# Layer 0 source-row gathers: a second column of each odd edge chunk after the first moved from the Pool queue to row fetches issued by the Scalar engine

A Trainium2 kernel in raw Bass, reviewed for correctness before it was run.

## The reference

~~~python
import numpy as np
import jax
import jax.numpy as jnp
def _softmax(x, axis=-1):
    return jax.nn.softmax(x, axis=axis)
def _gelu(x):
    return jax.nn.gelu(x, approximate=True)
def _silu(x):
    return jax.nn.silu(x)
def _sigmoid(x):
    return jax.nn.sigmoid(x)
def _layernorm(x, axis=-1, eps=1e-05):
    m = jnp.mean(x, axis=axis, keepdims=True)
    v = jnp.var(x, axis=axis, keepdims=True)
    return (x - m) / jnp.sqrt(v + eps)
def _scatter_add(tgt, idx, src, axis=0):
    return tgt.at[idx].add(src)
def _segment_sum(src, seg, n):
    return jax.ops.segment_sum(src, seg, n)
kernel_name = 'mk_gnn_resnorm_d2_gnn_r8_15daa0'
def setup_inputs(seed: int=0):
    np.random.seed(seed)
    _w = jnp.asarray
    def _rec_inputs():
        import jax
        import jax.numpy as jnp
        _gk = jax.random.key(seed)
        x = -0.0002117 + 1 * jax.random.normal(jax.random.fold_in(_gk, 1), (12500, 256), jnp.float32)
        src = jax.random.randint(jax.random.fold_in(_gk, 2), (200000,), 0, 12500, jnp.int32)
        dst = jax.random.randint(jax.random.fold_in(_gk, 3), (200000,), 0, 12500, jnp.int32)
        _o = jnp.argsort(dst, stable=True)
        src = src[_o]
        dst = dst[_o]
        edge_weight = jax.random.uniform(jax.random.fold_in(_gk, 12), (200000,), jnp.float32, 0.0, 0.999998)
        return (x, src, dst, edge_weight)
    x, src, dst, edge_weight = _rec_inputs()
    def _L0_gnn_setup():
        import jax, jax.numpy as jnp
        import numpy as np
        N, D_DIM, K, R = (12500, 256, 4, 16)
        E_RAND = 200000
        ETA, LAM, C = (0.5, 0.1, 0.5)
        key = jax.random.key(seed)
        k1, k2, k3, k4 = jax.random.split(key, 4)
        Z = jax.random.normal(k1, (N, D_DIM), jnp.float32)
        U = jax.random.normal(k2, (K, D_DIM, R), jnp.float32) / np.float32(np.sqrt(D_DIM))
        Dmat = jax.random.normal(k3, (D_DIM, D_DIM), jnp.float32) / np.float32(np.sqrt(D_DIM))
        head_w = jnp.ones((K,), jnp.float32) / K
        rnd = jax.random.randint(k4, (2, E_RAND), 0, N)
        loops = jnp.stack([jnp.arange(N), jnp.arange(N)])
        edge_index = jnp.concatenate([rnd, loops], axis=1)
        return {'Z': Z, 'U': U, 'Dmat': Dmat, 'head_w': head_w, 'edge_index': edge_index}
    _L0_gnn_all = _L0_gnn_setup()
    _L0_gnn_in = {k: v for k, v in _L0_gnn_all.items() if k in ('U', 'Dmat', 'head_w')}
    del _L0_gnn_all
    def _L1_gnn_setup():
        import jax, jax.numpy as jnp
        import numpy as np
        N = 12500
        E = 37500
        D = 256
        def _mean_aggregate(x, edge_index, num_nodes):
            src, dst = (edge_index[0], edge_index[1])
            msgs = x[src]
            summed = jax.ops.segment_sum(msgs, dst, num_segments=num_nodes)
            counts = jax.ops.segment_sum(jnp.ones((edge_index.shape[1],), x.dtype), dst, num_segments=num_nodes)
            return summed / jnp.maximum(counts, 1.0)[:, None]
        key = jax.random.key(seed)
        k1, k2, k3, k4, k5, k6 = jax.random.split(key, 6)
        x = jax.random.normal(k1, (N, D), dtype=jnp.float32)
        edge_index = jax.random.randint(k2, (2, E), 0, N, dtype=jnp.int64)
        edge_weight = jax.random.uniform(k3, (E,), dtype=jnp.float32)
        lim = 1.0 / np.sqrt(D)
        W_l = jax.random.uniform(k4, (D, D), dtype=jnp.float32, minval=-lim, maxval=lim)
        b_l = jax.random.uniform(k5, (D,), dtype=jnp.float32, minval=-lim, maxval=lim)
        W_r = jax.random.uniform(k6, (D, D), dtype=jnp.float32, minval=-lim, maxval=lim)
        return {'x': x, 'edge_index': edge_index, 'edge_weight': edge_weight, 'W_l': W_l, 'b_l': b_l, 'W_r': W_r}
    _L1_gnn_all = _L1_gnn_setup()
    _L1_gnn_in = {k: v for k, v in _L1_gnn_all.items() if k in ('W_l', 'b_l', 'W_r')}
    del _L1_gnn_all
    return {'x': x, 'src': src, 'dst': dst, 'edge_weight': edge_weight, 'L0_gnn_U': _L0_gnn_in['U'], 'L0_gnn_Dmat': _L0_gnn_in['Dmat'], 'L0_gnn_head_w': _L0_gnn_in['head_w'], 'L1_gnn_W_l': _L1_gnn_in['W_l'], 'L1_gnn_b_l': _L1_gnn_in['b_l'], 'L1_gnn_W_r': _L1_gnn_in['W_r']}
def reference(x, src, dst, edge_weight, L0_gnn_U, L0_gnn_Dmat, L0_gnn_head_w, L1_gnn_W_l, L1_gnn_b_l, L1_gnn_W_r):
    import jax
    import jax.numpy as jnp
    def _L0_gnn_ref(Z, U, Dmat, head_w, edge_index):
        import jax, jax.numpy as jnp
        import numpy as np
        N, D_DIM, K, R = (12500, 256, 4, 16)
        E_RAND = 200000
        ETA, LAM, C = (0.5, 0.1, 0.5)
        src, dst = (edge_index[0], edge_index[1])
        scale = np.float32(np.sqrt(R))
        ZU = jnp.einsum('nd,kdr->knr', Z, U)
        zs = ZU[:, src, :]
        zd = ZU[:, dst, :]
        logits = (zs * zd).sum(-1) / scale
        seg_max = jax.vmap(lambda l: jax.ops.segment_max(l, dst, num_segments=N))(logits)
        exp_l = jnp.exp(logits - seg_max[:, dst])
        seg_sum = jax.vmap(lambda e: jax.ops.segment_sum(e, dst, num_segments=N))(exp_l)
        alpha = exp_l / (seg_sum[:, dst] + 1e-16)
        weighted = alpha[..., None] * zs
        agg = jax.vmap(lambda w_: jax.ops.segment_sum(w_, dst, num_segments=N))(weighted)
        w = jax.nn.softmax(head_w)
        ssa = jnp.einsum('k,knr,kdr->nd', w, agg, U)
        Z_half = (1.0 - C) * Z + C * ssa
        DZ = Z_half @ Dmat.T
        residual = Z_half - DZ @ Dmat
        grad_step = Z_half + ETA * (residual @ Dmat)
        return jax.nn.relu(grad_step - ETA * LAM)
    def _L1_gnn_ref(x, edge_index, edge_weight, W_l, b_l, W_r):
        import jax, jax.numpy as jnp
        import numpy as np
        N = 12500
        E = 37500
        D = 256
        def _mean_aggregate(x, edge_index, num_nodes):
            src, dst = (edge_index[0], edge_index[1])
            msgs = x[src]
            summed = jax.ops.segment_sum(msgs, dst, num_segments=num_nodes)
            counts = jax.ops.segment_sum(jnp.ones((edge_index.shape[1],), x.dtype), dst, num_segments=num_nodes)
            return summed / jnp.maximum(counts, 1.0)[:, None]
        h = x
        agg = _mean_aggregate(x, edge_index, x.shape[0])
        out = agg @ W_l.T + b_l
        out = out + x @ W_r.T
        out = jax.nn.relu(out)
        return out + h
    edge_index = jnp.stack([src, dst])
    x = _layernorm(x + _L0_gnn_ref(x, L0_gnn_U, L0_gnn_Dmat, L0_gnn_head_w, edge_index), axis=-1)
    x = _layernorm(x + _L1_gnn_ref(x, edge_index, edge_weight, L1_gnn_W_l, L1_gnn_b_l, L1_gnn_W_r), axis=-1)
    return x
_drawn_inputs = setup_inputs
def setup_inputs(seed=0):
    import zlib
    import numpy as np
    out = dict(_drawn_inputs(seed))
    spreads = {'L0_gnn_head_w': (0.25, 0.6)}
    factors = {'L0_gnn_U': 3.195, 'L1_gnn_b_l': 4.6}
    for name, (base, spread) in spreads.items():
        noise = np.random.default_rng([zlib.crc32(name.encode()), seed]).standard_normal(out[name].shape)
        drawn = base * np.exp(spread * noise) if base else spread * noise
        out[name] = jnp.asarray(drawn.astype(out[name].dtype))
    for name, factor in factors.items():
        out[name] = (out[name] * factor).astype(out[name].dtype)
    return out
~~~

## The kernel before

This version passed the check below.

Parts that the change does not touch are left out, as marked.

~~~python
from contextlib import ExitStack
import concourse.bass as bass
from concourse import mybir
P = 128
ALU = mybir.AluOpType
ACT = mybir.ActivationFunctionType
AX_X = mybir.AxisListType.X
F32 = mybir.dt.float32
I32 = mybir.dt.int32
U32 = mybir.dt.uint32
ETA, LAM = 0.5, 0.1
STEP = ETA * LAM
MIX = 0.5
LOWEST = -1.0e38
OUT_OF_RANGE = float(1 << 20)
BF16 = mybir.dt.bfloat16
def wait(engine, semaphore, count):
    if not isinstance(count, int) or count > 0:
        engine.wait_ge(semaphore, count)
def rounds(engine, n, body):
    body(0)
    with engine.Fori(1, n) as i:
        body(i)
def gnn_kernel(nc, x, src, dst, U, Dmat, head_w, W_l, b_l, W_r, out):
    N, D = x.shape
    E, = src.shape
    H, _, R = U.shape
    F = H * R
    KD = D // P
    NB = -(-N // P)
    GB = 7
    NG = NB // GB
    GN = GB * P
    NQ = -(-GB // 2)
    PAIRS = [range(2 * q, min(2 * q + 2, GB)) for q in range(NQ)]
    BY_DVE = 1
    NP = NB * P
    TAIL = N - (NB - 1) * P
    C = 34
    NCH = 46
    COLS = C * NCH
    EP = COLS * P
    ELAST = E - COLS * (P - 1)
    ROW = F + 2 * H
    FW = 64
    NF = E // FW
    FP = 125
    FQ = NF // FP
    S1 = 3
    CA = 24
    GC = 4
    NGC = -(-C // GC)
    LOOK = S1 * C
    RB = 16
    U8 = mybir.dt.uint8
    NZ = 4
    NX = 4
    assert FP * FQ == NF and FQ * FW <= C * F and CA % GC == 0 and NGC % 2 == 1 and C % GC == 2 and NG * GB == NB and NG % NX == 2 and NCH % S1 == 1 and NCH % 2 == 0 and NG < NCH // S1 and 0 < ELAST <= COLS and NF * FW == E
    assert E <= EP and D == 2 * P
    zu_rows = nc.dram_tensor("zu_rows", (NP, F), F32, kind="Internal").ap()
    z_at_start = nc.dram_tensor("z_at_start", (EP + NP, F), F32, kind="Internal").ap()
    rows0 = nc.dram_tensor("rows0", (EP, ROW), F32, kind="Internal").ap()
    x1 = nc.dram_tensor("x1", (NP, D), F32, kind="Internal").ap()
    rows1 = nc.dram_tensor("rows1", (EP, D), F32, kind="Internal").ap()
    own = [nc.dram_tensor(f"own{k}", (NP, D), F32, kind="Internal").ap() for k in range(2)]
    with ExitStack() as ctx:
        def sb(name, shape, dt=F32):
            return ctx.enter_context(nc.sbuf_tensor("sb_" + name, shape, dt))
        def bank(name, n=1):
            return ctx.enter_context(nc.psum_tensor("ps_" + name, [P, n * 512], F32))
        def sem(name):
            return ctx.enter_context(nc.semaphore(name))
        def sems(name, n):
            return [sem(f"{name}{i}") for i in range(n)]
        big = sb("big", [P, S1 * C * D])
        slot1 = [big[:, s * C * D:(s + 1) * C * D].rearrange("p (c f) -> p c f", f=D) for s in range(S1)]
        at = [0]
        def in_big(words):
            at[0] += words
            assert at[0] <= S1 * C * D
            return big[:, at[0] - words:at[0]]
        regA = in_big(4 * C * F)
        dst_i = regA[:, 2 * C * F:2 * C * F + COLS + 2].bitcast(I32)
        zero = regA[:, C * F:2 * C * F]
        zs = [regA[:, s * C * F:(s + 1) * C * F].rearrange("p (c f) -> p c f", f=F) for s in range(2)]
        zd = [regA[:, (2 + s) * C * F:(3 + s) * C * F].rearrange("p (c f) -> p c f", f=F) for s in range(2)]
        zu = in_big(NB * F).rearrange("p (b f) -> p b f", f=F)
# ... lines 88 to 135 left out
        M = sb("M", [P, KD, D])
        G = sb("G", [F, D])
        WT = sb("WT", [P, 2, KD, D])
        bias = sb("bias", [1, D])
        hw = sb("hw", [F, 3, H])
        hws = sb("hws", [F, 4])
        digit = sb("digit", [FP, 2, FQ], I32)
        below = sb("below", [P, P])
        ones = sb("ones", [P, P])
# ... lines 145 to 147 left out
        frow = sb("frow", [P, NB])
        frow_i = sb("frow_i", [P, NB], I32)
        first = sb("first", [P, NB + 1])
        degree = sb("degree", [P, NB])
        filled = sb("filled", [P, NB])
        inv = sb("inv", [P, NB])
        tmpn = sb("tmpn", [P, NB])
        last_i = sb("last_i", [P, NB + 2 * GB], I32)
        scat_i = sb("scat_i", [P, NB], I32)
        endf = sb("endf", [P, 4])
        end_i = sb("end_i", [P, 1], I32)
        keep_all = sb("keep_all", [P, 1])
        idx = [sb(f"idx{s}", [P, C], I32) for s in range(S1)]
        row_bytes = [sb(f"row_bytes{k}", [P, n], I32) for k, n in ((0, NCH // 2), (1, NCH // S1))]
        stage = sb("stage", [1, 2, P], I32)
        zx = sb("zx", [P, F])
        nidx = [sb(f"nidx{s}", [P, GB], I32) for s in range(2)]
        zcar0 = sb("zcar0", [P, F])
        scar = sb("scar", [P, F + H])
        logit = sb("logit", [P, H, C])
        keepc = sb("keepc", [P, C])
        mx = [sb(f"mx{s}", [P, H, C + 1]) for s in range(2)]
        ex_sb = sb("ex_sb", [P, H, C])
        rec = sb("rec", [P, GB, H])
        stats = [sb(f"stats{s}", [P, GB, 6]) for s in range(2)]
        mv = [sb(f"mv{s}", [P, GB, 2]) for s in range(2)]
        rstd = [sb(f"rstd{s}", [P, GB]) for s in range(2)]
        shiftm = [sb(f"shiftm{s}", [P, GB]) for s in range(2)]
        got = scratch[:, 0:D]
        T0 = bank("T0")
        O0 = bank("O0")
        E0 = bank("E0")
        V0 = bank("V0", 5)
        T = [T0[:, :], E0[:, :]]
        O = [O0[:, :], V0[:, 0:512]]
        B = [V0[:, 512:1024], V0[:, 1024:1536]]
        Q = [V0[:, 1536:2048], V0[:, 2048:2560]]
# ... lines 185 to 192 left out
        def sums_at(j):
            at = (j // GC) % 2 * GC * D + j % GC * D if j < (NGC - 1) * GC else 2 * GC * D + j % GC * D
            return V0[:, at:at + D]
        car = E0[:, 0:D]
# ... lines 197 to 204 left out
        hot_made = sem("hot_made"); hist_made = sem("hist_made"); hist_scanned = sem("hist_scanned")
        rows_counted = sem("rows_counted"); row_step = sem("row_step"); rows_known = sem("rows_known")
        found_rows = sems("found_rows", 2)
        first_known = sem("first_known"); next_made = sem("next_made"); nodes_known = sem("nodes_known"); z_scattered = sem("z_scattered")
        zcar_loaded = sem("zcar_loaded")
        w_pe = sem("w_pe"); w_dve = sem("w_dve"); w_exp = sem("w_exp")
        idx_ready = sems("idx_ready", 2); zs_gathered = sems("zs_gathered", 2)
        zd_loaded = sems("zd_loaded", 2); zd_used = sems("zd_used", 2)
        zd_filled = sem("zd_filled"); zcar_saved = sem("zcar_saved"); product_done = sem("product_done")
        kneg_done = sem("kneg_done"); kp_copied = sem("kp_copied"); mcar_done = sem("mcar_done"); max_done = sem("max_done")
        diff_done = sem("diff_done"); exp_done = sem("exp_done"); exp_sb_done = sem("exp_sb_done"); weights_read = sem("weights_read"); max_stored = sem("max_stored")
        restart_added = sem("restart_added"); weighted = sem("weighted")
        sums_done = sems("sums_done", 2); scar_saved = sem("scar_saved"); rows0_stored = sems("rows0_stored", 2)
        mend_pe = sem("mend_pe"); mend_dve = sem("mend_dve"); mend_act = sem("mend_act"); mend_dma = sem("mend_dma")
        zd_begun = sem("zd_begun"); head_made = sem("head_made"); sums_begun = sem("sums_begun")
        bg_loaded = sems("bg_loaded", 2); bg_turned = sems("bg_turned", 2); bg_copied = sems("bg_copied", 2)
        bg_made = sems("bg_made", 2); bg_out = sems("bg_out", 2); bg_done = sems("bg_done", 2)
        bg_stored = sems("bg_stored", 2)
        def slot_sems(name):
            return [sems(f"{name}{layer}_", 2) for layer in range(2)]
        n_gathered = slot_sems("n_gathered"); n_loaded = [sems(f"n_loaded{layer}_", NX) for layer in range(2)]; n_stored = slot_sems("n_stored")
        agg_step = sem("agg_step"); own_added = sem("own_added"); n_idx = sems("n_idx", 2); n_scaled = sem("n_scaled"); n_turned = sems("n_turned", 2)
        n_copied = sems("n_copied", 2); n_made = sems("n_made", 2); n_taken = sems("n_taken", 2)
        n_summed = sems("n_summed", 2); n_stats = sems("n_stats", 2); n_mv = sems("n_mv", 2)
        n_std = sems("n_std", 2); n_inv = sems("n_inv", 2); n_rstd = sems("n_rstd", 2); n_normed = sems("n_normed", 2)
        idx1_ready = sems("idx1_ready", S1); r_gathered = [sems(f"r_gathered{k}_", S1) for k in range(2)]
        keepc_made = sem("keepc_made"); col_summed = sem("col_summed"); col_copied = sem("col_copied")
        r_stored = sems("r_stored", S1); car1_saved = sem("car1_saved")
        rows_scaled = sem("rows_scaled"); stage_loaded = sems("stage_loaded", 2); row_fetched = sems("row_fetched", 2)
        zx_copied = sem("zx_copied")
        DA = 15
        NW = 5
        gate = sem("gate")
        block = ctx.enter_context(nc.Block())
        def zs_landed(i, s):
            return 16 * (C + (C - s) * i)
        def edge_cols(dram, c):
            return dram.rearrange("(p c) f -> p c f", p=P)[:, bass.ds(c * C, C), :]
        def blocks(dram, g, first_block, n):
            return dram[bass.ds((g * GB + first_block) * P, n * P), :].rearrange("(b p) f -> p b f", p=P)
        def node_group(dram, g):
            return blocks(dram, g, 0, GB)
        def node_groups_of(engine, body):
            for u in range(NX):
                body(0, u)
            with engine.Fori(1, NG // NX) as t:
                for u in range(NX):
                    body(t, u)
            for u in range(NG % NX):
                body(NG // NX, u)
        @block.sync
        def _(sp):
# ... lines 257 to 266 left out
            EVEN = 112
            def load_edges():
# ... lines 269 to 271 left out
                for a, b in ((0, EVEN), (EVEN, P - 1)):
                    sp.dma_start(dst_i[a:b, 1:COLS + 1], whole_d[a:b]).then_inc(edges_loaded, 16)
                    sp.dma_start(src_i[a:b, 0:COLS], whole_s[a:b]).then_inc(edges_loaded, 16)
                sp.dma_start(dst_i[P - 1:P, 1:ELAST + 1],
                             dst[COLS * (P - 1):E].rearrange("(p c) -> p c", p=1)).then_inc(edges_loaded, 16)
# ... lines 277 to 310 left out
            sp.wait_ge(zcar_loaded, 16)
            rows_at = [sp.alloc_register(f"row{k}") for k in range(RB)]
            def stage_rows(layer, i):
                with nc.allow_non_contiguous_dma(reason="a word of each partition"):
                    sp.dma_start(stage[0:1, layer, :], row_bytes[layer][:, bass.ds(i, 1)]
                                 ).then_inc(stage_loaded[layer], 16)
            def fetch_rows(layer, to, table, width):
                flat = table.rearrange("(a n) f -> a (n f)", a=1).bitcast(U8)
                for p0 in range(0, P, RB):
                    sp.load(rows_at, stage[0:1, layer, p0:p0 + RB])
                    for k in range(RB):
                        at_byte = sp.snap(rows_at[k], min_val=0, max_val=(N - 1) * 4 * width)
                        sp.dma_start(to[p0 + k:p0 + k + 1, :].bitcast(U8), flat[:, bass.ds(at_byte, 4 * width)]
                                     ).then_inc(row_fetched[layer], 16)
            def load_zd(i):
                for s in range(2):
                    wait(sp, zd_used[s], i)
                    sp.dma_start(zd[s], edge_cols(z_at_start[0:EP, :], 2 * i + s)).then_inc(zd_loaded[s], 16)
            def fetch_zx(i):
                stage_rows(0, i + 1)
                sp.wait_ge(stage_loaded[0], 16 * (i + 1))
                sp.sem_inc(gate, 1)
                wait(sp, zx_copied, i)
                sp.sem_inc(gate, 1)
                fetch_rows(0, zx[:, :], zu_rows, F)
            load_zd(0)
            bg_load(0, 0)
            sp.wait_ge(rows_scaled, 2)
            fetch_zx(0)
            with sp.Fori(1, NG - 1) as i:
                load_zd(i)
                bg_store(0, i - 1)
                bg_load(0, i)
                fetch_zx(i)
            load_zd(NG - 1)
            bg_store(0, NG - 2)
            bg_load(0, NG - 1, rows=TAIL)
            fetch_zx(NG - 1)
            load_zd(NG)
            bg_store(0, NG - 1)
            fetch_zx(NG)
            with sp.Fori(NG + 1, NCH // 2 - 1) as i:
                load_zd(i)
                fetch_zx(i)
            load_zd(NCH // 2 - 1)
            def node_in(layer, t, u, rows=P):
                g = NX * t + u
                wait(sp, n_taken[0] if layer == 0 else n_summed[1], NQ * (g - NX + 1))
                sp.dma_start(yg[u], node_group(own[layer], g)).then_inc(n_loaded[layer][u], 16)
                if layer == 0:
                    wait(sp, n_summed[0], NQ * (g - NX + 1))
                load_group(xn[u], x if layer == 0 else x1, g, n_loaded[layer][u], rows)
            def more_nodes(layer):
                with sp.Fori(1, NG // NX) as t:
                    for u in range(NX):
                        node_in(layer, t, u)
# ... lines 367 to 403 left out
            sp.wait_ge(bg_stored[1], 16 * NG)
            sp.wait_ge(r_stored[1], 32 * (NCH // S1))
            for u in range(2):
                node_in(1, 0, u)
            for k in range(NCH - 2, NCH):
                store_rows1(k // S1, k % S1)
            sp.wait_ge(r_stored[2], 32 * (NCH // S1))
            for u in range(2, NX):
                node_in(1, 0, u)
# ... lines 413 to 416 left out
        def _(pool):
# ... lines 418 to 432 left out
            pool.wait_ge(pads_set, 3)
            with nc.allow_non_contiguous_dma(reason="a word of each partition"):
                pool.dma_start(dst_i[1:P, 0:1], whole_d[:, COLS - 1:COLS]).then_inc(edge_ends, 16)
                pool.dma_start(dst_i[0:P - 1, COLS + 1:COLS + 2],
                               dst[COLS:COLS * (P - 1) + 1:COLS].rearrange("(p c) -> p c", c=1)
                               ).then_inc(edge_ends, 16)
            def gather(to, table, index, done, limit=None):
                more = {} if limit is None else dict(bounds_check=limit, oob_is_err=False)
                pool.indirect_dma_start(to, None, table, bass.IndirectOffsetOnAxis(ap=index.bitcast(U32), axis=0),
                                        **more).then_inc(done, 16)
            dst_rows = dst.rearrange("(r j) -> r j", j=FW)
            pool.wait_ge(rows_known, 1)
            for b in range(NB):
                gather(found[:, b, :], dst_rows, frow_i[:, b:b + 1], found_rows[b // (NB // 2)])
            def gather_zs(i, s):
                pool.wait_ge(idx_ready[s], i + 1)
                wait(pool, sums_done[s], i)
                pool.sem_inc(gate, 1)
                first = isinstance(i, int) and i == 0
                for j in range(C if s == 0 or first else C - 1):
                    gather(zs[s][:, j, :], zu_rows, idx[s][:, j:j + 1], zs_gathered[s])
            pool.wait_ge(zu_stored, 16 * NG)
            gather_zs(0, 0)
            pool.wait_ge(nodes_known, 1)
            for q in range(NZ):
                pool.wait_ge(zero_filled[q], 16 * len(range(q, NCH, NZ)))
            for b in range(NB):
                pool.indirect_dma_start(z_at_start, bass.IndirectOffsetOnAxis(ap=scat_i[:, b:b + 1].bitcast(U32), axis=0),
                                        zu[:, b, :], None).then_inc(z_scattered, 16)
            gather(zcar0[:, :], zu_rows, dst_i[:, 1:2], zcar_loaded)
            gather_zs(0, 1)
            with pool.Fori(1, NCH // 2) as i:
                for s in range(2):
                    gather_zs(i, s)
            for s in range(2):
                pool.wait_ge(rows0_stored[s], 16 * (NCH // 2))
            pool.wait_ge(mend_dve, 1)
            gather(got[:, 0:ROW], rows0, end_i[:, 0:1], mend_dma, EP - 1)
            pool.wait_ge(mend_dve, DA)
            pool.indirect_dma_start(rows0, bass.IndirectOffsetOnAxis(ap=end_i[:, 0:1].bitcast(U32), axis=0),
                                    got[:, 0:ROW], None, bounds_check=EP - 1, oob_is_err=False
                                    ).then_inc(mend_dma, 16)
            pool.wait_ge(mend_dma, 32)
            def node_gathers(layer):
                def body(i):
                    for s in range(2):
                        g = 2 * i + s
                        pool.wait_ge(n_idx[layer], g + 1)
                        wait(pool, n_scaled if layer == 0 else n_turned[1], g - 1 if layer == 0 else NQ * (g - 1))
                        pool.sem_inc(gate, 1)
                        for b in range(GB):
# ... lines 484 to 498 left out
            for s in range(S1):
                pool.wait_ge(r_stored[s], 32 * (NCH // S1 + (s < NCH % S1)))
            pool.wait_ge(mend_dve, DA + 1)
            gather(got[:, :], rows1, end_i[:, 0:1], mend_dma, EP - 1)
# ... lines 503 to 509 left out
        def _(pe):
# ... lines 511 to 553 left out
            pe.matmul(Q[0][:, 0:NB], shift[:, :], first[:, 0:NB], start=True, stop=False)
            pe.matmul(Q[0][:, 0:NB], wrap[:, :], first[:, 1:NB + 1], start=False, stop=True).then_inc(next_made, 1)
            for m in range(KD):
                for k in range(KD):
# ... lines 558 to 614 left out
            def dense(layer):
                parts = 1 if layer == 0 else KD
                width = F if layer == 0 else P
                def body(t, u):
                    g, s = NX * t + u, u % 2
                    pe.wait_ge(n_scaled if layer == 0 else n_gathered[1][s],
                               g + 1 if layer == 0 else 16 * GB * (2 * t + u // 2 + 1))
                    for q in range(NQ):
# ... lines 623 to 664 left out
        def _(act):
# ... lines 666 to 669 left out
            def fill(k, q):
                wait(act, zero_filled[q], 16 * k)
                act.dma_start(z_flat[:, bass.ds((NZ * k + q) * C * F, C * F)], zero).then_inc(zero_filled[q], 16)
            act.wait_ge(zero_set, 1)
            def project(i):
                for s in range(2):
                    for q in range(NQ):
# ... lines 677 to 679 left out
                        act.wait_ge(xt_made, 2 * NQ * i + n + 1)
                        act.copy(tileT[n % 2][:, 0:width], T[n % 2][:, 0:width]).then_inc(xt_copied, 1)
                    act.sem_inc(xg_used[s], 1)
                    act.wait_ge(zu_made, 2 * i + s + 1)
                    act.copy(zu[:, bass.ds((2 * i + s) * GB, GB), :],
                             B[s][:, 0:GB * F].rearrange("p (b f) -> p b f", f=F)).then_inc(zu_copied, 1)
            rounds(act, NG // 2, project)
            act.wait_ge(edges_loaded, 16 * 6)
            for s in range(2):
                act.copy(idx[s][:, :], src_i[:, s * C:(s + 1) * C]).then_inc(idx_ready[s], 1)
            for k in range(NG // 2, -(-NCH // NZ)):
                for q in range(min(NZ, NCH - NZ * k)):
                    fill(k, q)
            act.wait_ge(w_dve, 8)
            act.activation(hw[:, 1, :], hw[:, 0, :], ACT.Exp, bias=hws[:, 0:1]).then_inc(w_exp, 1)
            def background_step(layer, g, b):
                if b < GB:
                    act.wait_ge(bg_turned[layer], GB * g + b + 1)
                    act.copy(tileT[b % 2][:, 0:KD * P], T[0][:, 0:KD * P]).then_inc(bg_copied[layer], 1)
                if b == 0:
                    wait(act, bg_stored[layer], 16 * g)
                else:
                    act.wait_ge(bg_made[layer], GB * g + b)
                    to, o = hg[0][:, b - 1, :], O[0][:, 0:D]
                    ins = act.activation(to, o, ACT.Identity, bias=neg_step[:, 0:1]) if layer == 0 else act.copy(to, o)
                    ins.then_inc(bg_out[layer], 1)
                if b == GB:
                    act.wait_ge(bg_out[layer], GB * (g + 1))
                    act.sem_inc(bg_done[layer], 1)
            def background(layer, g):
                for b in range(GB + 1):
                    background_step(layer, g, b)
            def weights_of_edges(i, with_background, fetched=True):
                for s in range(2):
                    act.wait_ge(diff_done, 2 * (2 * i + s + 1))
                    wait(act, weights_read, 2 * i + s)
                    act.activation(ex_sb[:, :, :].rearrange("p h c -> p (h c)"), E0[:, H * C:2 * H * C], ACT.Exp,
                                   scale=1.0 / float(R) ** 0.5).then_inc(exp_sb_done, 1)
                    act.wait_ge(exp_sb_done, 2 * i + s + 1)
                    act.activation(E0[:, 0:2 * H * C], E0[:, 0:2 * H * C], ACT.Exp,
                                   scale=1.0 / float(R) ** 0.5).then_inc(exp_done, 1)
                    wait(act, rows0_stored[s], 16 * i)
                    act.copy(row0[s][:, :, F + H:ROW], mx[s][:, :, 1:C + 1].rearrange("p h c -> p c h")
                             ).then_inc(max_stored, 1)
                    act.wait_ge(sums_done[s], i + 1)
                    act.wait_ge(max_stored, 2 * i + s + 1)
                    act.dma_start(edge_cols(rows0, 2 * i + s), row0[s]).then_inc(rows0_stored[s], 16)
                    act.wait_ge(zs_gathered[s], zs_landed(i, s))
                    act.copy(idx[s][:, :], src_i[:, bass.ds((2 * i + s + 2) * C, C)]).then_inc(idx_ready[s], 1)
                    if with_background and s == 0:
                        background(0, i)
                    if s == 1 and fetched:
                        act.wait_ge(row_fetched[0], 16 * P * (i + 1))
                        act.copy(zs[1][:, C - 1, :], zx[:, :]).then_inc(zx_copied, 1)
            weights_of_edges(0, True)
            with act.Fori(1, NG) as i:
                weights_of_edges(i, True)
            with act.Fori(NG, NCH // 2 - 1) as i:
                weights_of_edges(i, False)
            weights_of_edges(NCH // 2 - 1, False, fetched=False)
            scale = 1.0 / float(R) ** 0.5
            act.wait_ge(mend_dve, 8)
            act.activation(scratch[0:F, 512:512 + 2 * P], scratch[0:F, 512:512 + 2 * P], ACT.Exp, scale=scale
                           ).then_inc(mend_act, 1)
            act.wait_ge(mend_dve, 13)
            act.activation(scratch[:, 512:512 + 2 * F], scratch[:, 512:512 + 2 * F], ACT.Exp, scale=scale
                           ).then_inc(mend_act, 1)
            def node_groups(layer):
                width, part = (P, F) if layer == 0 else (KD * P, P)
                def std(i, s):
                    act.wait_ge(n_mv[layer], GB * (2 * i + s + 1))
# ... lines 751 to 760 left out
                def store(i, s, rows=P):
                    g = 2 * i + s
                    dram = x1 if layer == 0 else out
                    act.wait_ge(n_normed[layer], g + 1)
                    act.dma_start(blocks(dram, g, 0, GB - 1), normed[s][:, 0:GB - 1, :]).then_inc(n_stored[layer][s], 16)
# ... lines 766 to 812 left out
        def _(dve):
# ... lines 814 to 820 left out
            dve.memset(dst_i[:, 0:1], -1).then_inc(pads_set, 1)
            dve.memset(src_i[:, :], 0).then_inc(pads_set, 1)
            dve.memset(last_i[:, NB:NB + 2 * GB], 0)
            dve.memset(neg_step[:, :], -ETA * LAM)
# ... lines 825 to 881 left out
            dve.tensor_tensor(inv[:, :], inv[:, :], filled[:, :], ALU.mult)
            dve.tensor_tensor(scat_i[:, :], first[:, 0:NB], tmpn[:, :], ALU.add).then_inc(nodes_known, 1)
            dve.wait_ge(weights_loaded, 16 * NW)
            dve.wait_ge(w_pe, 1)
# ... lines 886 to 894 left out
            for k in range(KD):
                dve.scalar_tensor_tensor(out=M[:, k, k * P:(k + 1) * P], in0=ident[:, :], scalar=MIX,
                                         in1=M[:, k, k * P:(k + 1) * P], op0=ALU.mult, op1=ALU.add
                                         ).then_inc(w_dve, 1)
            dve.tensor_scalar(hws[:, 1:2], part[0:F, :], 1.0 / COLS, None, ALU.mult).then_inc(w_dve, 1)
            dve.wait_ge(w_dve, 6)
            done(dve.tensor_reduce(hws[:, 2:3], hw[:, 0, :], AX_X, ALU.max))
            done(dve.tensor_scalar(hws[:, 0:1], hws[:, 2:3], -1.0, None, ALU.mult))
            for h in range(H):
                ins = dve.tensor_scalar(hw[:, 2, h:h + 1], hws[:, 1:2], float(h * R) - 0.5, None, ALU.is_gt)
            done(ins)
            dve.sem_inc(w_dve, 2)
            done(dve.tensor_tensor(hw[:, 2, 0:H - 1], hw[:, 2, 0:H - 1], hw[:, 2, 1:H], ALU.subtract))
            dve.wait_ge(w_exp, 1)
            dve.tensor_reduce(hws[:, 2:3], hw[:, 1, :], AX_X, ALU.add)
            done(dve.tensor_tensor(hw[:, 0, :], hw[:, 1, :], hw[:, 2, :], ALU.mult))
            done(dve.tensor_reduce(hws[:, 3:4], hw[:, 0, :], AX_X, ALU.add))
            done(dve.reciprocal(hws[:, 2:3], hws[:, 2:3]))
            done(dve.tensor_tensor(hws[:, 3:4], hws[:, 3:4], hws[:, 2:3], ALU.mult))
            dve.wait_ge(w_pe, 5)
            dve.tensor_scalar(G[0:F, :], O[1][0:F, 0:D], hws[:, 3:4], None, ALU.mult).then_inc(w_dve, 1)
            for to, times in ((M, 1.0), (WT[:, 1], 2.0)):
                for k in range(KD):
                    dve.scalar_tensor_tensor(out=to[:, k, k * P:(k + 1) * P], in0=ident[:, :], scalar=times,
                                             in1=to[:, k, k * P:(k + 1) * P], op0=ALU.mult, op1=ALU.add
                                             ).then_inc(w_dve, 1)
            for k, step, width in ((0, 2, F), (1, S1, D)):
                last_cols = src_i[:, 0:NCH // step * step * C].rearrange("p (i c) -> p i c", c=step * C)[:, :, 2 * C - 1]
                dve.tensor_scalar(row_bytes[k][:, :], last_cols, float(4 * width), None, ALU.mult
                                  ).then_inc(rows_scaled, 1)
            dve.memset(scar[:, :], 0.0)
            done(dve.memset(mx[1][:, :, C:C + 1], LOWEST))
            dve.wait_ge(zcar_loaded, 16)
            done(dve.tensor_copy(zcar, zcar0[:, :]))
            def edge_chunks(i):
                for s in range(2):
                    c = 2 * i + s
                    kp = keep[:, bass.ds(c * C, C)]
                    kp0 = keep[:, bass.ds(c * C, 1)]
                    dve.wait_ge(zd_loaded[s], 16 * (i + 1))
                    wait(dve, zcar_saved, c)
                    dve.tensor_copy(kp_ps, kp).then_inc(kp_copied, 1)
                    dve.scalar_tensor_tensor(out=zd[s][:, 0, :], in0=zcar, scalar=kp0, in1=zd[s][:, 0, :],
                                             op0=ALU.mult, op1=ALU.add).then_inc(zd_begun, 1)
                    dve.tensor_scalar(kneg, kp, -1.0, -LOWEST, ALU.add, ALU.mult).then_inc(kneg_done, 1)
                    dve.tensor_copy(mx[s][:, :, 0:1], mx[1 - s][:, :, C:C + 1]).then_inc(mcar_done, 1)
                    dve.wait_ge(zd_begun, c + 1)
                    dve.wait_ge(kp_copied, c + 1)
                    for f in range(F):
                        ins = dve.tensor_tensor_scan(zd_full[:, :, f], kp_ps, zd[s][:, :, f], 0.0, ALU.mult, ALU.add)
                    ins.then_inc(zd_filled, 1)
                    dve.wait_ge(zd_filled, c + 1)
                    dve.tensor_copy(zcar, zd_full[:, C - 1, :]).then_inc(zcar_saved, 1)
                    dve.wait_ge(zs_gathered[s], zs_landed(i, s))
                    if s == 1:
                        wait(dve, zx_copied, i)
                    dve.tensor_tensor(zd[s], zd_full, zs[s], ALU.mult).then_inc(product_done, 1)
                    dve.wait_ge(product_done, c + 1)
                    dve.tensor_reduce(logit[:, :, :].rearrange("p h c -> p c h"),
                                      zd[s].rearrange("p c (h r) -> p c h r", r=R), AX_X, ALU.add
                                      ).then_inc(zd_used[s], 1)
                    dve.wait_ge(zd_used[s], i + 1)
                    dve.wait_ge(kneg_done, c + 1)
                    dve.wait_ge(mcar_done, c + 1)
                    wait(dve, max_stored, c)
                    for h in range(H):
                        ins = dve.tensor_tensor_scan(mx[s][:, h, 1:C + 1], kneg, logit[:, h, :],
                                                     mx[s][:, h, 0:1], ALU.add, ALU.max)
                    ins.then_inc(max_done, 1)
                    dve.wait_ge(max_done, c + 1)
                    dve.tensor_tensor(ex[:, 0, :, :], mx[s][:, :, 0:C], kneg.unsqueeze(1).broadcast_to([P, H, C]),
                                      ALU.add).then_inc(restart_added, 1)
# ... lines 967 to 972 left out
                    wide = ex[:, 1, :, :].rearrange("p h c -> p c h").unsqueeze(3).broadcast_to([P, C, H, R])
                    zs4 = zs[s].rearrange("p c (h r) -> p c h r", r=R)
                    dve.tensor_tensor(zs4, zs4, wide, ALU.mult).then_inc(weighted, 1)
                    wait(dve, scar_saved, c)
# ... lines 977 to 985 left out
                    dve.wait_ge(head_made, c + 1)
                    dve.tensor_tensor(zs[s][:, 0, :], zhead, zs[s][:, 0, :], ALU.add).then_inc(sums_begun, 1)
                    dve.wait_ge(sums_begun, c + 1)
                    for f in range(F):
# ... lines 990 to 1003 left out
            mend(dve.memset(got[:, :], 0.0), read_next=False)
            dve.wait_ge(scar_saved, NCH)
            dve.wait_ge(max_stored, NCH)
            def over_heads(ap):
                return ap.unsqueeze(2).broadcast_to([P, H, R])
# ... lines 1009 to 1064 left out
            def scale(g, half, s):
                next_indices(0, g, half, s)
                wait(dve, n_scaled, g)
                dve.tensor_scalar(rec[:, :, :], ng0[s][:, :, F:F + H], 1e-16, None, ALU.add).then_inc(agg_step, 1)
                dve.wait_ge(agg_step, 3 * g + 1)
                dve.reciprocal(rec[:, :, :], rec[:, :, :]).then_inc(agg_step, 1)
# ... lines 1071 to 1086 left out
            def combine(layer, t, u):
# ... lines 1088 to 1091 left out
                for q in range(NQ + 1):
# ... lines 1093 to 1114 left out
                    if q > 0:
                        dve.wait_ge(n_taken[0] if layer == 0 else n_summed[1], NQ * g + q)
                        for b in PAIRS[q - 1]:
                            dve.bn_stats(stats[s][:, b, :], hg[s][:, b, :]).then_inc(n_stats[layer], 1)
# ... lines 1119 to 1135 left out
            for s in range(S1):
                dve.tensor_copy(idx[s][:, :], src_i[:, s * C:(s + 1) * C]).then_inc(idx1_ready[s], 1)
            def sum_rows(i, s):
                c = S1 * i + s
                wait(dve, col_summed, c * C)
                dve.tensor_copy(keepc[:, :], keep[:, bass.ds(c * C, C)]).then_inc(keepc_made, 1)
                dve.wait_ge(keepc_made, c + 1)
                for j in range(C):
# ... lines 1144 to 1157 left out
                    dve.scalar_tensor_tensor(out=sums_at(j), in0=before, scalar=keepc[:, j:j + 1],
                                             in1=slot1[s][:, j, :], op0=ALU.mult, op1=ALU.add
                                             ).then_inc(col_summed, 1)
                dve.tensor_copy(idx[s][:, :], src_i[:, bass.ds((c + S1) * C, C)]).then_inc(idx1_ready[s], 1)
                dve.wait_ge(col_summed, (c + 1) * C)
                dve.tensor_copy(car, sums_at(C - 1)).then_inc(car1_saved, 1)
# ... lines 1164 to 1166 left out
            mend(dve.memset(got[:, :], 0.0))
            dve.wait_ge(car1_saved, NCH + 1)
            mend(dve.tensor_copy(scratch[:, 512:512 + D], car), read_next=False)
            mend(dve.tensor_copy(scratch[:, 512 + D:512 + D + P], keep_all[:, 0:1].broadcast_to([P, P])))
# ... lines 1171 to 1194 left out
_INS = ['x', 'src', 'dst', 'L0_gnn_U', 'L0_gnn_Dmat', 'L0_gnn_head_w', 'L1_gnn_W_l', 'L1_gnn_b_l', 'L1_gnn_W_r']
def kernel(**inputs):
# ... lines 1197 to 1203 left out
    for name in _INS:
        a = _np.ascontiguousarray(inputs[name])
        arrays[f"in_{name}_dram"] = a
        args.append(nc.dram_tensor(f"in_{name}_dram", a.shape, _mybir.dt.from_np(a.dtype), kind="ExternalInput").ap())
    args.append(nc.dram_tensor("out_dram", inputs["x"].shape, _mybir.dt.float32, kind="ExternalOutput").ap())
# ... lines 1209 to 1212 left out
~~~

## The change

The Pool queue issues one indirect gather per column of `zs`, and the sync engine already relieves it of column C-1 of every odd chunk after the first by fetching rows one by one from a table of byte offsets. This version lets the Scalar engine do the same for column C-2. It keeps its own offset table `row_bytes_act`, staging row `stage_act` and buffer `zx_act`, and spreads the 128 row fetches over the waits of a trip in four portions. The next trip begins by copying `zx_act` into `zs[1][:, C - 2, :]`, and Pool gathers only C-2 columns of an odd chunk after the first trip.

~~~diff
--- before.py
+++ after.py
@@ -51,8 +51,10 @@
     GC = 4
     NGC = -(-C // GC)
     LOOK = S1 * C
     RB = 16
+    RA = 8
+    ROWS = ((0, 24), (24, 48), (48, 72), (72, P))
     U8 = mybir.dt.uint8
     NZ = 4
     NX = 4
     assert FP * FQ == NF and FQ * FW <= C * F and CA % GC == 0 and NGC % 2 == 1 and C % GC == 2 and NG * GB == NB and NG % NX == 2 and NCH % S1 == 1 and NCH % 2 == 0 and NG < NCH // S1 and 0 < ELAST <= COLS and NF * FW == E
@@ -160,8 +162,11 @@
         idx = [sb(f"idx{s}", [P, C], I32) for s in range(S1)]
         row_bytes = [sb(f"row_bytes{k}", [P, n], I32) for k, n in ((0, NCH // 2), (1, NCH // S1))]
         stage = sb("stage", [1, 2, P], I32)
         zx = sb("zx", [P, F])
+        row_bytes_act = sb("row_bytes_act", [P, NCH // 2], I32)
+        stage_act = sb("stage_act", [1, P], I32)
+        zx_act = sb("zx_act", [P, F])
         nidx = [sb(f"nidx{s}", [P, GB], I32) for s in range(2)]
         zcar0 = sb("zcar0", [P, F])
         scar = sb("scar", [P, F + H])
         logit = sb("logit", [P, H, C])
@@ -231,14 +236,15 @@
         keepc_made = sem("keepc_made"); col_summed = sem("col_summed"); col_copied = sem("col_copied")
         r_stored = sems("r_stored", S1); car1_saved = sem("car1_saved")
         rows_scaled = sem("rows_scaled"); stage_loaded = sems("stage_loaded", 2); row_fetched = sems("row_fetched", 2)
         zx_copied = sem("zx_copied")
+        stage_act_loaded = sem("stage_act_loaded"); act_fetched = sem("act_fetched"); zx_act_copied = sem("zx_act_copied")
         DA = 15
         NW = 5
         gate = sem("gate")
         block = ctx.enter_context(nc.Block())
         def zs_landed(i, s):
-            return 16 * (C + (C - s) * i)
+            return 16 * (C + (C - 2 * s) * i)
         def edge_cols(dram, c):
             return dram.rearrange("(p c) f -> p c f", p=P)[:, bass.ds(c * C, C), :]
         def blocks(dram, g, first_block, n):
             return dram[bass.ds((g * GB + first_block) * P, n * P), :].rearrange("(b p) f -> p b f", p=P)
@@ -334,9 +340,9 @@
                 sp.sem_inc(gate, 1)
                 fetch_rows(0, zx[:, :], zu_rows, F)
             load_zd(0)
             bg_load(0, 0)
-            sp.wait_ge(rows_scaled, 2)
+            sp.wait_ge(rows_scaled, 3)
             fetch_zx(0)
             with sp.Fori(1, NG - 1) as i:
                 load_zd(i)
                 bg_store(0, i - 1)
@@ -448,9 +454,9 @@
                 pool.wait_ge(idx_ready[s], i + 1)
                 wait(pool, sums_done[s], i)
                 pool.sem_inc(gate, 1)
                 first = isinstance(i, int) and i == 0
-                for j in range(C if s == 0 or first else C - 1):
+                for j in range(C if s == 0 or first else C - 2):
                     gather(zs[s][:, j, :], zu_rows, idx[s][:, j:j + 1], zs_gathered[s])
             pool.wait_ge(zu_stored, 16 * NG)
             gather_zs(0, 0)
             pool.wait_ge(nodes_known, 1)
@@ -708,9 +714,29 @@
                     act.sem_inc(bg_done[layer], 1)
             def background(layer, g):
                 for b in range(GB + 1):
                     background_step(layer, g, b)
+            rows_at = [act.alloc_register(f"act_row{k}") for k in range(RA)]
+            z_bytes = zu_rows.rearrange("(a n) f -> a (n f)", a=1).bitcast(U8)
+            def stage_rows(i):
+                with nc.allow_non_contiguous_dma(reason="a word of each partition"):
+                    act.dma_start(stage_act[0:1, :], row_bytes_act[:, bass.ds(i, 1)]).then_inc(stage_act_loaded, 16)
+            def fetch_rows(i, first, end):
+                if first == 0:
+                    act.wait_ge(stage_act_loaded, 16 * (i + 1))
+                    act.sem_inc(gate, 1)
+                    wait(act, zx_act_copied, i)
+                    act.sem_inc(gate, 1)
+                for p0 in range(first, end, RA):
+                    act.load(rows_at, stage_act[0:1, p0:p0 + RA])
+                    for k in range(RA):
+                        at_byte = act.snap(rows_at[k], min_val=0, max_val=(N - 1) * 4 * F)
+                        act.dma_start(zx_act[p0 + k:p0 + k + 1, :].bitcast(U8), z_bytes[:, bass.ds(at_byte, 4 * F)]
+                                      ).then_inc(act_fetched, 16)
             def weights_of_edges(i, with_background, fetched=True):
+                if not (isinstance(i, int) and i == 0):
+                    act.wait_ge(act_fetched, 16 * P * i)
+                    act.copy(zs[1][:, C - 2, :], zx_act[:, :]).then_inc(zx_act_copied, 1)
                 for s in range(2):
                     act.wait_ge(diff_done, 2 * (2 * i + s + 1))
                     wait(act, weights_read, 2 * i + s)
                     act.activation(ex_sb[:, :, :].rearrange("p h c -> p (h c)"), E0[:, H * C:2 * H * C], ACT.Exp,
@@ -720,18 +746,26 @@
                                    scale=1.0 / float(R) ** 0.5).then_inc(exp_done, 1)
                     wait(act, rows0_stored[s], 16 * i)
                     act.copy(row0[s][:, :, F + H:ROW], mx[s][:, :, 1:C + 1].rearrange("p h c -> p c h")
                              ).then_inc(max_stored, 1)
+                    if fetched:
+                        fetch_rows(i, *ROWS[2 * s])
                     act.wait_ge(sums_done[s], i + 1)
                     act.wait_ge(max_stored, 2 * i + s + 1)
                     act.dma_start(edge_cols(rows0, 2 * i + s), row0[s]).then_inc(rows0_stored[s], 16)
                     act.wait_ge(zs_gathered[s], zs_landed(i, s))
                     act.copy(idx[s][:, :], src_i[:, bass.ds((2 * i + s + 2) * C, C)]).then_inc(idx_ready[s], 1)
+                    if s == 0 and fetched:
+                        fetch_rows(i, *ROWS[1])
                     if with_background and s == 0:
                         background(0, i)
                     if s == 1 and fetched:
                         act.wait_ge(row_fetched[0], 16 * P * (i + 1))
                         act.copy(zs[1][:, C - 1, :], zx[:, :]).then_inc(zx_copied, 1)
+                        fetch_rows(i, *ROWS[3])
+                        stage_rows(i + 1)
+            act.wait_ge(rows_scaled, 3)
+            stage_rows(0)
             weights_of_edges(0, True)
             with act.Fori(1, NG) as i:
                 weights_of_edges(i, True)
             with act.Fori(NG, NCH // 2 - 1) as i:
@@ -921,8 +955,10 @@
             for k, step, width in ((0, 2, F), (1, S1, D)):
                 last_cols = src_i[:, 0:NCH // step * step * C].rearrange("p (i c) -> p i c", c=step * C)[:, :, 2 * C - 1]
                 dve.tensor_scalar(row_bytes[k][:, :], last_cols, float(4 * width), None, ALU.mult
                                   ).then_inc(rows_scaled, 1)
+            before_last = src_i[:, 0:NCH * C].rearrange("p (i c) -> p i c", c=2 * C)[:, :, 2 * C - 2]
+            dve.tensor_scalar(row_bytes_act[:, :], before_last, float(4 * F), None, ALU.mult).then_inc(rows_scaled, 1)
             dve.memset(scar[:, :], 0.0)
             done(dve.memset(mx[1][:, :, C:C + 1], LOWEST))
             dve.wait_ge(zcar_loaded, 16)
             done(dve.tensor_copy(zcar, zcar0[:, :]))
@@ -947,8 +983,9 @@
                     dve.tensor_copy(zcar, zd_full[:, C - 1, :]).then_inc(zcar_saved, 1)
                     dve.wait_ge(zs_gathered[s], zs_landed(i, s))
                     if s == 1:
                         wait(dve, zx_copied, i)
+                        wait(dve, zx_act_copied, i)
                     dve.tensor_tensor(zd[s], zd_full, zs[s], ALU.mult).then_inc(product_done, 1)
                     dve.wait_ge(product_done, c + 1)
                     dve.tensor_reduce(logit[:, :, :].rearrange("p h c -> p c h"),
                                       zd[s].rearrange("p c (h r) -> p c h r", r=R), AX_X, ALU.add
~~~

## The check

The check is the build for the chip, then a run in the instruction-level simulator with its race detector on. The run must end, and the outputs must be finite and agree with the reference within bounds. The ways it can end:

A. it passes
B. a data race: two accesses to the same memory (SBUF, PSUM or DRAM) that nothing orders, a PSUM bank conflict among them
C. a semaphore race: a wait that different increments can meet, or an increment or clear that is not ordered with a wait and can change what the wait sees
D. deadlock or hang: instructions wait on each other for ever, whether the build finds the cycle, the simulator stops, or the run times out
E. NaN or inf turns up in an output or on the way
F. wrong values: finite, but they differ from the reference by more than the check allows
G. a read of memory that was never written or still holds another tile's data, or an access out of bounds
H. the build refuses the kernel: no space, an operand or instruction that the hardware rules do not allow, or a check of the builder such as low-precision accumulation
I. the chip stops the program with an error

## The review, before the run

Numbers used: C=34, NCH=46, 23 trips of two chunks, F=64, P=128.

**Counts on `zs_gathered[1]`.** Pool issues 34 gathers in trip 0 and 32 in each later trip. `zs_landed(i, 1)` is 16*(34+32*i), which matches. For s=0 it is unchanged. Safe.

**`zs[1][:, C-2, :]`.** The Scalar engine writes it at the head of trip i. It has passed `act.wait_ge(sums_done[s], i + 1)` for s=1 in the trip before, so the old readers are done. In trip 0 it also waited for all 34 gathers. Later Pool gathers touch columns 0 to 31 only. DVE reads after the new `wait(dve, zx_act_copied, i)`, and copies run in trips 1..i, so the count is exact. No race.

**`zx_act`.** Fetches of trip i follow `wait(act, zx_act_copied, i)`. The copy in trip i+1 waits for 16*128*(i+1), exactly what has been issued by then. `ROWS` covers 24+24+24+56 = 128 rows, each portion a multiple of `RA`=8. The last trip fetches nothing and waits for 22 trips' worth, which 22 trips issued. Safe.

**`stage_act`.** One DMA is in flight at a time. The wait is 16*(i+1), with i+1 issued. The next staging is issued after the last `act.load` of the trip, on the same engine, as SP already does. The highest column staged is 22, inside the table of 23.

**`rows_scaled`.** DVE makes three increments, and both waiters ask for 3. DVE needs nothing from the Scalar engine's edge loop before them. No cycle.

**`zu_rows` in DRAM.** Fetches begin after `diff_done`, which follows gathers that Pool issued after `zu_stored`. Ordered.

**Deadlock.** The head of trip i waits only for the Scalar engine's own earlier DMAs. DVE's new wait is met before the Scalar engine waits for anything of trip i. Safe.

**Space and numerics.** About 860 bytes per partition and three semaphores are added. Offsets reach 12499*256, below 2^24, so the fp32 product is exact.

**Which rows are fetched.** This place deserves the least trust.
- `before_last` takes column 2C-2 of group i, so `row_bytes_act[:, i]` holds edge column 68*i+66. That is column C-2 of chunk 2i+1, the sources of trip i itself.
- SP's `fetch_zx(i)` stages `stage_rows(0, i + 1)`, so in trip i it fetches the rows of trip i+1.
- The Scalar engine stages `stage_rows(0)` before the loop and `stage_rows(i + 1)` at the end of trip i. Its `fetch_rows(i, ...)` therefore runs with table column i.
- The copy of those rows happens at the head of trip i+1.

In numbers, trip 0 fetches the sources of edge column 66. Trip 1 puts them into `zs[1][:, 32, :]`, where edge column 134 is due. Every later trip is late by one in the same way, and table column 22 is staged but never fetched. Neither the table nor the copy carries a compensating shift. Staging columns 1 and i+2, or a table shifted by one group, would be needed.

No semaphore can notice this, because all counts agree and all addresses are valid. The values stay finite, being real rows of `zu_rows`.

**Size of the error.** 22*128 = 2816 edge slots, nearly all of them real edges, get a wrong source in both the logit and the weighted sum. With U scaled by 3.195, entries of ZU have a spread near 3.2. Logits then have a spread near 10, so the softmax is close to one-hot. A wrong edge often displaces, or is missing as, the winner of a head among about 16 edges. On the order of a thousand nodes change by a few tenths or more after the layernorm, and layer 1 spreads that to their neighbours. This is far above rounding.

Remaining doubt lies in register pressure on the Scalar engine, how the detector treats `act.load`, and a loose bound.

A 4%, B 4%, C 1%, D 2%, E 1%, F 84%, G 1%, H 3%, I 0%.

Forecast: F

## The result

The version gave wrong values.

~~~text
output 0 (12500, 256): relative error 6.643e-02 (under 2e-2 is asked for); farthest at (11574, 7): 2.7161388397216797 for 0.4427378475666046
~~~

## Why

**The fault is an off-by-one in trips.** The new Scalar-engine path fetches the source rows of trip i and delivers them in trip i+1.

**What the table holds.** `before_last` is `src_i[:, 0:NCH * C]` cut into groups of 2C = 68 columns, taken at `2 * C - 2` = 66. So column i of `row_bytes_act` holds the byte offsets for edge column 68*i+66. That is column C-2 = 32 of chunk 2i+1, the odd chunk of trip i itself.

**Which column is used.** `stage_rows(0)` runs before the loop, and each trip that fetches ends with `stage_rows(i + 1)`. During trip i, `stage_act` therefore holds table column i, and the four `fetch_rows(i, ...)` portions read those rows of `zu_rows`.

**Where the rows go.** The head of the next trip waits for `16 * P * i` and runs `act.copy(zs[1][:, C - 2, :], zx_act[:, :])`. In trip 1 that puts the sources of edge column 66 where edge column 134 belongs. Trips 2 to 22 are late by one in the same way.

The sync engine's path, kept from the version that passed, differs at exactly this point. `fetch_zx(i)` stages `stage_rows(0, i + 1)`, so trip i fetches for trip i+1. The change took over delivery one trip later but staged column i.

**How the message comes about.** Pool no longer gathers column C-2 of an odd chunk after trip 0, so nothing else supplies the right row. The misplaced rows are real rows of `zu_rows`, so values stay finite. DVE uses them in the product that gives the logits and again in the weighted sum.

The slots number 22*128 = 2816. The last partition holds ELAST = 200000 - 1564*127 = 1372 edges, so three of its slots (columns 1426, 1494 and 1562) are padding, and 2813 real edges get the source of the edge 68 columns earlier. Edges are sorted by destination, about 16 to a node, and the bad columns of a partition are 68 apart. The errors therefore fall on many different nodes, and layer 1's mean passes them to neighbours. The tool reports 6.643e-02 where less than 2e-2 is asked.

Every count agrees: 16*(34+32*i) on `zs_gathered[1]`, 16*128*i on `act_fetched`, and i on `zx_act_copied`. Semaphores order the transfers; they say nothing about which rows were moved.

**Smallest repair, not run.** No run of a repair is shown. Shifting the table by one group changes a single line:

`before_last = src_i[:, 2 * C:(NCH + 2) * C].rearrange("p (i c) -> p i c", c=2 * C)[:, :, 2 * C - 2]`

Column i then holds the sources of trip i+1, and staging, waits and copies stay as they are. The added columns exist: the Scalar engine's copy into `idx` in trip 22 already reads `src_i` up to column 48C. They hold zeros from `dve.memset(src_i[:, :], 0)`, and the last staged column is never fetched.

Staging columns 1 and i+2 instead would need one more change. Trip 21 would then stage column 23 of a table whose columns are 0 to 22.

**Not settled.** No run shows the repaired kernel within the bound, so a second, smaller numeric error is not excluded. The expected error was not computed from the 2813 edges, and nothing shown ties node 11574 to one of them.

## On a chip

Yes. The wrong offsets are staged and fetched whatever the timing, so a run that finishes on a chip would give the same kind of wrong node features, and nothing in this fault would raise an error. This rests on the index arithmetic in the code; no chip run is shown.

## The review in hindsight

The forecast was right. The deciding step set three lines side by side: what a table column means ("the sources of trip i itself"), which column is staged when, and "The copy of those rows happens at the head of trip i+1." Comparing with SP's `stage_rows(0, i + 1)` and working trip 0 into trip 1 (column 66 where 134 is due) closed it. The review reached this after finding every count correct, and did not take agreeing counts as proof of right data.

One real flaw lies in the proposed cure, "Staging columns 1 and i+2". The last trip that fetches is 21, so that would stage column 23, while the review itself had noted a "table of 23" columns, 0 to 22. The other cure it named, a table shifted by one group, fits if the slice of `src_i` starts and ends two chunks later.

## What to carry to other kernels

When work is moved to a path that fetches ahead, write down three trip numbers: the one the index belongs to, the one that fetches, and the one that consumes. Work the first two trips through with real column numbers. A wait for the full count of all the transfers issued on a semaphore shows that they landed, not that they carried the right rows. If an existing path does the same job, compare its index expressions term by term, and check a shifted index against the table's end in the last trip that uses it.
